# A change to a kernel

A Trainium2 kernel in raw Bass. Each change is traced through the code before it is run; then its result is given, and at the end why.

## The inputs

The reference program's inputs, by name, type and shape:

~~~text
x: float32 [6250, 96]
src: int32 [100000]
dst: int32 [100000]
edge_attr_32: float32 [100000, 32]
edge_weight: float32 [100000]
L0_gnn_mW1: float32 [128, 96]
L0_gnn_mb1: float32 [96]
L0_gnn_mW2: float32 [96, 96]
L0_gnn_mb2: float32 [96]
L0_gnn_gW1: float32 [128, 96]
L0_gnn_gb1: float32 [96]
L0_gnn_gW2: float32 [96, 1]
L0_gnn_gb2: float32 [1]
L0_gnn_uW1: float32 [192, 96]
L0_gnn_ub1: float32 [96]
L0_gnn_uW2: float32 [96, 96]
L0_gnn_ub2: float32 [96]
L0_gnn_ln_g: float32 [96]
L0_gnn_ln_b: float32 [96]
L1_gnn_W: float32 [96, 96]
L1_gnn_b: float32 [96]
~~~

## The kernel

This version passes the check below.

~~~python
import concourse.bass as bass
from concourse import mybir
from contextlib import ExitStack
P = 128
N, E = 6250, 100000
ND, ED = 96, 32
TG = 8
GE = TG * P
TURNS = -(-E // (2 * GE))
NG = 2 * TURNS
NT = NG * TG
NB = -(-N // P)
NP = NB * P
W = 80
NW = -(-NP // W)
AW = NP + 2 * W
VC = ND + 2
HC = 2 * ND
SLOTS = 4
PAIRS = TURNS // 2
LAG = 2
SQUASH_AFTER = 1
EPS = 1e-5
ROOT_SEED = float(0x5F3759DF)
assert ND + ED == P and NB == TURNS == 2 * PAIRS + 1
def gnn_kernel(nc, t, out):
    fp32, i32, bf16 = mybir.dt.float32, mybir.dt.int32, mybir.dt.bfloat16
    ALU = mybir.AluOpType
    ACT = mybir.ActivationFunctionType
    AX = mybir.AxisListType.X
    ds = bass.ds
    x1s_table = nc.dram_tensor("x1s_table", [NP, ND], fp32, kind="Internal").ap()
    ctx = ExitStack()
    with ctx:
        def sb(name, shape, dt=fp32):
            return ctx.enter_context(nc.sbuf_tensor(name, shape, dt))
        def sem(name):
            return ctx.enter_context(nc.semaphore(name))
        ident = sb("ident", [P, P])
        before = sb("before", [P, NG])
        ones = sb("ones", [P, P])
        ones_b = sb("ones_b", [P, P], bf16)
        iota_w = sb("iota_w", [P, W])
        iota_i = sb("iota_i", [P, W], i32)
        win_i = sb("win_i", [P, NW], i32)
        win_off = sb("win_off", [P, NW])
        due_i = sb("due_i", [P, 1], i32)
        due = sb("due", [P, 1])
        pick_w = sb("pick_w", [P, 1])
        w1 = sb("w1", [P, HC])
        b1 = sb("b1", [3, 2, HC])
        b1_rest = sb("b1_rest", [3, 2, HC])
        b1_part = sb("b1_part", [3, 2, HC])
        b1_sum = sb("b1_sum", [3, 2, HC])
        b1_hi = sb("b1_hi", [3, 2, HC], bf16)
        b1_split = sb("b1_split", [P, 2, HC], bf16)
        gw2 = sb("gw2", [P, ND])
        gb2 = sb("gb2", [P, 1])
        half_gb2 = sb("half_gb2", [P, 1])
        mw2 = sb("mw2", [ND + 1, ND])
        uw1x = sb("uw1x", [ND + 1, ND])
        uw1a = sb("uw1a", [ND, ND])
        uw2 = sb("uw2", [ND + 1, ND])
        w_gcn = sb("w_gcn", [ND, ND])
        ln_g = sb("ln_g", [P, ND])
        ln_b = sb("ln_b", [P, ND])
        b_gcn = sb("b_gcn", [P, ND])
        dst_rows = sb("dst_rows", [NG, GE], i32)
        lo = sb("lo", [NG, 1])
        hi = sb("hi", [NG, 1])
        reach = sb("reach", [NG, 1])
        crossed = sb("crossed", [NG, NW])
        extra = sb("extra", [NG, 1])
        spread = sb("spread", [NG, 3 * NG + 1])
        lo_all = sb("lo_all", [P, NG])
        steer = sb("steer", [1, 3 * NG + 1], i32)
        dst_i = sb("dst_i", [P, NT], i32)
        dst_rel = sb("dst_rel", [P, NT])
        weight = sb("weight", [P, NT])
        x_t = sb("x_t", [ND + 1, NP])
        x_nat = sb("x_nat", [P, NB, ND])
        x1b = sb("x1b", [P, NB, ND])
        dinv = sb("dinv", [P, NB])
        acc1 = sb("acc1", [VC, AW])
        acc2 = sb("acc2", [ND, AW])
        idx = [sb(f"idx{v}", [P, TG], i32) for v in range(SLOTS)]
        rows = [sb(f"rows{v}", [P, TG, ND]) for v in range(SLOTS)]
        feat = [sb(f"feat{u}", [P, GE]) for u in range(2)]
        hid = [sb(f"hid{u}", [P, TG, HC]) for u in range(2)]
        vals = [sb(f"vals{u}", [P, TG, VC]) for u in range(2)]
        hot = [sb(f"hot{u}", [P, TG, W]) for u in range(2)]
        logit = [sb(f"logit{u}", [P, TG]) for u in range(2)]
        squash = [sb(f"squash{u}", [P, TG]) for u in range(2)]
        prod = sb("prod", [P, TG, ND])
        far_rel = sb("far_rel", [P, TG])
        far_hot = sb("far_hot", [P, TG, W])
        agg_t = sb("agg_t", [ND, P])
        upd_t = sb("upd_t", [ND + 1, P])
        wsum = sb("wsum", [P, P])
        h = sb("h", [P, ND])
        h_g = sb("h_g", [P, ND])
        h2 = sb("h2", [P, ND])
        h2_c = sb("h2_c", [P, ND])
        xs = sb("xs", [P, ND])
        y = sb("y", [P, ND])
        stats = sb("stats", [P, 2, 6])
        mv = sb("mv", [P, 2, 2])
        rin = sb("rin", [P, 3])
        root = sb("root", [P, 3])
        step = sb("step", [P, 3])
        deg = sb("deg", [P, 1])
        def psum(name):
            return ctx.enter_context(nc.psum_tensor(name, [P, 512], fp32))
        ps_xt = [psum(f"ps_xt{k}") for k in range(2)]
        ps_hid = [psum(f"ps_hid{k}") for k in range(2)]
        ps_win = [psum(f"ps_win{k}") for k in range(2)]
        ps_bt = psum("ps_bt")
        ps_bn = psum("ps_bn")
        s_win_in = sem("s_win_in")
        s_dst = sem("s_dst")
        s_w1 = sem("s_w1")
        s_wts = sem("s_wts")
        s_nodes = sem("s_nodes")
        s_const = sem("s_const")
        s_fill = sem("s_fill")
        s_chain = sem("s_chain")
        s_spread = sem("s_spread")
        s_bcast = sem("s_bcast")
        s_steer = sem("s_steer")
        s_bias = sem("s_bias")
        s_idx = [sem(f"s_idx{v}") for v in range(SLOTS)]
        s_edge = [sem(f"s_edge{u}") for u in range(2)]
        s_rows = [sem(f"s_rows{v}") for v in range(SLOTS)]
        s_xt = sem("s_xt")
        s_feat = sem("s_feat")
        s_pre = sem("s_pre")
        s_gelu = sem("s_gelu")
        s_logit = sem("s_logit")
        s_squash = sem("s_squash")
        s_vals = sem("s_vals")
        s_win = sem("s_win")
        s_acc = sem("s_acc")
        s_far_hot = sem("s_far_hot")
        s_far_win = sem("s_far_win")
        s_wsum = sem("s_wsum")
        s_agg = sem("s_agg")
        s_aggc = sem("s_aggc")
        s_upre = sem("s_upre")
        s_ugelu = sem("s_ugelu")
        s_upd = sem("s_upd")
        s_updr = sem("s_updr")
        s_xs = sem("s_xs")
        s_xst = sem("s_xst")
        s_xstc = sem("s_xstc")
        s_xsw = sem("s_xsw")
        s_idx2 = [sem(f"s_idx2{v}") for v in range(SLOTS)]
        s_rows2 = [sem(f"s_rows2{v}") for v in range(SLOTS)]
        s_hot2 = sem("s_hot2")
        s_win2 = [sem(f"s_win2{u}") for u in range(2)]
        s_acc2 = sem("s_acc2")
        s_far_hot2 = sem("s_far_hot2")
        s_far_win2 = sem("s_far_win2")
        s_sum2 = sem("s_sum2")
        s_fin = sem("s_fin")
        s_finr = sem("s_finr")
        s_y = sem("s_y")
        s_out = sem("s_out")
        def at(eng, place):
            return place if isinstance(place, int) else eng.snap(place)
        def wait(eng, s, count):
            if not isinstance(count, int) or count > 0:
                eng.wait_ge(s, count)
        def run_pass(eng, step_fn, block_a=None, block_b=None, lag_b=LAG + 1, close=None, finish=None):
            def second_part(b):
                if block_b is not None:
                    block_b(b)
            def turn(k, q, easy):
                i = 2 * k + q
                if not (isinstance(i, int) and i == 0):
                    step_fn(k, 2 * q, easy, None)
                if easy and not (isinstance(i, int) and i < lag_b):
                    second_part(i - lag_b)
                step_fn(k, 2 * q + 1, easy, None if not easy or (isinstance(i, int) and i < LAG) else i - LAG)
            step_fn(0, 0, True, None)
            eng.wait_ge(s_steer, 1)
            hard = eng.value_load(steer[0:1, 3 * NG:3 * NG + 1], min_val=0, max_val=NG * NW)
            with eng.If(hard < 1):
                for i in range(4):
                    turn(i // 2, i % 2, True)
                with eng.Fori(2, PAIRS) as k:
                    turn(k, 0, True)
                    turn(k, 1, True)
                turn(PAIRS, 0, True)
                if close is not None:
                    close(True)
                for b in range(TURNS - lag_b, NB - LAG - 1):
                    second_part(b)
                if block_a is not None:
                    for b in range(NB - LAG, NB):
                        block_a(b)
                        second_part(b - 1)
                    second_part(NB - 1)
                if finish is not None:
                    finish()
            with eng.Else():
                turn(0, 0, False)
                turn(0, 1, False)
                with eng.Fori(1, PAIRS) as k:
                    turn(k, 0, False)
                    turn(k, 1, False)
                turn(PAIRS, 0, False)
                if close is not None:
                    close(False)
                if block_a is not None:
                    block_a(0)
                    with eng.Fori(1, NB) as b:
                        block_a(b)
                        second_part(b - 1)
                    second_part(NB - 1)
                if finish is not None:
                    finish()
        def spaced(items):
            return items + [None] * (TG // 2 - len(items))
        src_view = t["src_t"].rearrange("p (g c) -> p g c", g=NG)
        edge_view = t["edge_t"].rearrange("f (g c) -> f g c", g=NG)
        x1s_view = x1s_table.rearrange("(b p) c -> p b c", p=P)
        out_view = out.rearrange("(b p) c -> p b c", p=P)
        def flat(ap):
            return ap.rearrange("p a b -> p (a b)")
        WTS = [(w1[:, 0:ND], t["mW1"]), (w1[:, ND:HC], t["gW1"]),
               (b1[:, 0, 0:ND], t["mb1_3"]), (b1[:, 0, ND:HC], t["gb1_3"]),
               (b1[:, 1, 0:ND], t["mb1_3"]), (b1[:, 1, ND:HC], t["gb1_3"]),
               (gw2[:, :], t["gW2"]), (gb2[:, :], t["gb2"]),
               (mw2[0:ND, :], t["mW2"]), (mw2[ND:ND + 1, :], t["mb2"]),
               (uw1x[0:ND, :], t["uW1"][0:ND, :]), (uw1x[ND:ND + 1, :], t["ub1"]),
               (uw1a[:, :], t["uW1"][ND:HC, :]),
               (uw2[0:ND, :], t["uW2"]), (uw2[ND:ND + 1, :], t["ub2"]),
               (w_gcn[:, :], t["W"]), (ln_g[:, :], t["ln_g"]), (ln_b[:, :], t["ln_b"]),
               (b_gcn[:, :], t["b"])]
        N_W1 = 6
        W1_LANDED, WTS_LANDED = 16 * N_W1, 16 * (len(WTS) - N_W1)
        block = ctx.enter_context(nc.Block())
        @block.sync
        def _(sp):
            def load_idx(g, v, sems):
                sp.dma_start(idx[v][:, :], src_view[:, ds(g, 1), :].rearrange("p o c -> p (o c)")).then_inc(sems[v], 16)
            def load1(k, v, easy, b):
                if isinstance(k, int) and k == 0:
                    return
                g = at(sp, SLOTS * k + v)
                sp.wait_ge(s_xt, 2 * g - 6)
                load_idx(g, v, s_idx)
            load_idx(0, 0, s_idx)
            load_idx(1, 1, s_idx)
            sp.dma_start(dst_rows[:, :], t["dst_rows"]).then_inc(s_win_in, 16)
            sp.dma_start(feat[0][ND:P, :], edge_view[:, 0, :]).then_inc(s_edge[0], 16)
            for dst, src in WTS[:N_W1]:
                sp.dma_start(dst, src).then_inc(s_w1, 16)
            load_idx(2, 2, s_idx)
            load_idx(3, 3, s_idx)
            sp.dma_start(dst_i[:, :], t["dst_t"]).then_inc(s_dst, 16)
            sp.dma_start(weight[:, :], t["weight_t"]).then_inc(s_dst, 16)
            for dst, src in WTS[N_W1:]:
                sp.dma_start(dst, src).then_inc(s_wts, 16)
            sp.dma_start(feat[1][ND:P, :], edge_view[:, 1, :]).then_inc(s_edge[1], 16)
            sp.dma_start(x_t[:, :], t["x_t"]).then_inc(s_nodes, 16)
            sp.dma_start(x_nat[:, :, :], t["x_nat"].rearrange("(b p) c -> p b c", p=P)).then_inc(s_nodes, 16)
            run_pass(sp, load1)
            def load2(k, v, easy, b):
                g = at(sp, SLOTS * k + v)
                if isinstance(k, int) and k == 0:
                    sp.wait_ge(s_xt, 2 * (NG - (NG - 1 - v) % SLOTS))
                else:
                    sp.wait_ge(s_win2[v % 2], 2 * k + v // 2 - 1)
                load_idx(g, v, s_idx2)
            run_pass(sp, load2)
        @block.gpsimd
        def _(pool):
            def gathers(landed, v, table, idx_sem, rows_sem, known):
                pool.wait_ge(*known)
                pool.wait_ge(idx_sem[v], landed)
                for k in range(TG):
                    nc.gpsimd.indirect_dma_start(
                        out=rows[v][:, k, :], out_offset=None, in_=table,
                        in_offset=bass.IndirectOffsetOnAxis(ap=idx[v][:, k:k + 1], axis=0)).then_inc(rows_sem[v], 16)
            def const(ins):
                ins.then_inc(s_const, 1)
                return 1
            n_const = 0
            gathers(16, 0, t["x_nat"], s_idx, s_rows, (s_idx[0], 16))
            n_const += const(nc.gpsimd.memset(ident[:, :], 0.0))
            n_const += const(nc.gpsimd.memset(ones[:, :], 1.0))
            n_const += const(nc.gpsimd.memset(ones_b[:, :], 1.0))
            n_const += const(nc.gpsimd.iota(iota_i[:, :], [[1, W]], base=0, channel_multiplier=0))
            n_const += const(nc.gpsimd.iota(win_i[:, :], [[W, NW]], base=0, channel_multiplier=0))
            n_const += const(nc.gpsimd.iota(due_i[:, :], [[0, 1]], base=-P * (LAG - 1), channel_multiplier=P // 2))
            pool.wait_ge(s_const, n_const)
            n_const += const(nc.gpsimd.affine_select(out=ident[:, :], in_=ident[:, :], compare_op=ALU.not_equal, fill=1.0,
                                                     base=0, pattern=[[-1, P]], channel_multiplier=1))
            n_const += const(nc.gpsimd.affine_select(out=before[:, :], in_=ones[:, 0:NG], compare_op=ALU.is_gt, fill=0.0,
                                                     base=0, pattern=[[1, NG]], channel_multiplier=-1))
            n_const += const(nc.gpsimd.affine_select(out=pick_w[:, :], in_=ones[:, 0:1], compare_op=ALU.is_gt, fill=0.0,
                                                     base=-ND, pattern=[[0, 1]], channel_multiplier=1))
            assert n_const == N_CONST
            for v in range(1, SLOTS):
                gathers(16, v, t["x_nat"], s_idx, s_rows, (s_idx[v], 16))
            with pool.Fori(32, 16 * PAIRS + 1, 16) as landed:
                for v in range(SLOTS):
                    gathers(landed, v, t["x_nat"], s_idx, s_rows, (s_idx[v], 16))
            for v in range(NG - SLOTS * PAIRS):
                gathers(16 * (PAIRS + 1), v, t["x_nat"], s_idx, s_rows, (s_idx[v], 16))
            pool.wait_ge(s_xsw, 16 * NB)
            with pool.Fori(16, 16 * PAIRS + 1, 16) as landed:
                for v in range(SLOTS):
                    gathers(landed, v, x1s_table, s_idx2, s_rows2, (s_xsw, 16 * NB))
            for v in range(NG - SLOTS * PAIRS):
                gathers(16 * (PAIRS + 1), v, x1s_table, s_idx2, s_rows2, (s_xsw, 16 * NB))
        @block.tensor
        def _(pe):
            pe.wait_ge(s_const, N_CONST)
            pe.wait_ge(s_spread, 1)
            nc.tensor.matmul(ps_bn[:, 0:3 * NG + 1], ones[0:NG, :], spread[:, :], start=True, stop=True).then_inc(s_bcast, 1)
            def window(g, u, easy, lhs, rws, acc_sem, win_sem, far_hot_sem, far_win_sem):
                wait(pe, acc_sem, g - 1)
                for k in range(TG):
                    mm = nc.tensor.matmul(ps_win[u][0:rws, 0:W], lhs[:, k, :], hot[u][:, k, :],
                                          start=(k == 0), stop=(k == TG - 1))
                mm.then_inc(win_sem, 1)
                if easy:
                    return
                more = pe.value_load(steer[0:1, ds(NG + g, 1)], min_val=0, max_val=NW - 1)
                with pe.If(more > 0):
                    done = pe.value_load(steer[0:1, ds(2 * NG + g, 1)], min_val=0, max_val=NW * NG)
                    with pe.Fori(1, more + 1) as w:
                        pe.wait_ge(far_hot_sem, done + w)
                        for k in range(TG):
                            mm = nc.tensor.matmul(ps_win[u][0:rws, 0:W], lhs[:, k, :], far_hot[:, k, :],
                                                  start=(k == 0), stop=(k == TG - 1))
                        mm.then_inc(far_win_sem, 1)
            def window1(g, u, easy):
                pe.wait_ge(s_vals, g + 1)
                window(g, u, easy, vals[u], VC, s_acc, s_win, s_far_hot, s_far_win)
            def transposes(k, v):
                g = SLOTS * k + v
                pe.wait_ge(s_rows[v], 16 * TG * (k + 1))
                for m in range(TG):
                    if m % 4 == 0:
                        wait(pe, s_feat, 2 * g - 1 + m // 4)
                    mm = nc.tensor.transpose(ps_xt[m // 4][0:ND, P * (m % 4):P * (m % 4 + 1)], rows[v][:, m, :], ident[:, :])
                    if m % 4 == 3:
                        mm.then_inc(s_xt, 1)
            def step1(k, v, easy, b):
                g, u = SLOTS * k + v, v % 2
                if isinstance(g, int) and g == 0:
                    transposes(0, 0)
                if not (isinstance(g, int) and g == NG - 1):
                    transposes(k + (v + 1) // SLOTS, (v + 1) % SLOTS)
                beside = [] if b is None else [lambda: agg(b), None, lambda: upd_in(b), lambda: upd_out(b)]
                for j, also in enumerate(spaced(beside)):
                    if j == 0:
                        if isinstance(g, int) and g == 0:
                            pe.wait_ge(s_w1, W1_LANDED)
                            pe.wait_ge(s_bias, 1)
                        pe.wait_ge(s_edge[u], 16 * (2 * k + v // 2 + 1))
                    if j % 2 == 0:
                        pe.wait_ge(s_feat, 2 * g + j // 2 + 1)
                    wait(pe, s_gelu, 4 * g + j - 1)
                    nc.tensor.matmul(ps_hid[j % 2][:, 0:2 * HC], ones_b[:, :], flat(b1_split[:, :, :]), start=True, stop=False)
                    for q in range(2):
                        m = 2 * j + q
                        mm = nc.tensor.matmul(ps_hid[j % 2][:, HC * q:HC * (q + 1)], feat[u][:, P * m:P * (m + 1)], w1[:, :],
                                              start=False, stop=(q == 1))
                    mm.then_inc(s_pre, 1)
                    if also is not None:
                        also()
                if not (isinstance(g, int) and g == 0):
                    window1(g - 1, 1 - u, easy)
            def close1(easy):
                window1(NG - 1, 1, easy)
            def agg(b):
                if isinstance(b, int) and b >= NB - LAG:
                    pe.wait_ge(s_acc, NG)
                else:
                    pe.wait_ge(s_acc, 2 * b + 2 * LAG)
                if isinstance(b, int) and b == 0:
                    pe.wait_ge(s_wts, WTS_LANDED)
                    pe.wait_ge(s_nodes, 32)
                    pe.wait_ge(s_fill, 1)
                wait(pe, s_xstc, b - 1)
                nc.tensor.matmul(ps_bt[0:ND, 0:P], mw2[:, :], acc1[0:ND + 1, ds(P * b, P)], start=True, stop=True).then_inc(s_agg, 1)
            def upd_in(b):
                pe.wait_ge(s_aggc, b + 1)
                nc.tensor.matmul(ps_bt[0:ND, P:2 * P], uw1x[:, :], x_t[:, ds(P * b, P)], start=True, stop=False)
                nc.tensor.matmul(ps_bt[0:ND, P:2 * P], uw1a[:, :], agg_t[:, :], start=False, stop=True).then_inc(s_upre, 1)
                wait(pe, s_updr, b)
                pe.wait_ge(s_wsum, b + 1)
                nc.tensor.matmul(ps_bn[:, ND:ND + 1], wsum[ND:VC, :], pick_w[ND:VC, :], start=True, stop=True)
            def upd_out(b):
                pe.wait_ge(s_ugelu, b + 1)
                nc.tensor.matmul(ps_bn[:, 0:ND], upd_t[:, :], uw2[:, :], start=True, stop=True).then_inc(s_upd, 1)
            def block1a(b):
                agg(b)
                upd_in(b)
                upd_out(b)
            def block1b(b):
                wait(pe, s_xstc, b)
                pe.wait_ge(s_xs, b + 1)
                nc.tensor.transpose(ps_bt[0:ND, 2 * P:3 * P], xs[:, :], ident[:, :]).then_inc(s_xst, 1)
            run_pass(pe, step1, block1a, block1b, LAG + 2, close=close1)
            def step2(k, v, easy, b):
                g, u = SLOTS * k + v, v % 2
                pe.wait_ge(s_rows2[v], 16 * TG * (k + 1))
                pe.wait_ge(s_hot2, g + 1)
                window(g, u, easy, rows[v], ND, s_acc2, s_win2[u], s_far_hot2, s_far_win2)
                if b is not None:
                    block2(b)
            def block2(b):
                pe.wait_ge(s_sum2, b + 1)
                wait(pe, s_finr, b)
                nc.tensor.matmul(ps_bn[:, 0:ND], agg_t[:, :], w_gcn[:, :], start=True, stop=True).then_inc(s_fin, 1)
            run_pass(pe, step2, block2)
        @block.scalar
        def _(act):
            def copy_rows(g, u):
                for m in range(2):
                    act.wait_ge(s_xt, 2 * g + m + 1)
                    nc.scalar.activation(feat[u][0:ND, 4 * P * m:4 * P * (m + 1)], ps_xt[m][0:ND, :], ACT.Copy).then_inc(s_feat, 1)
            def step1(k, v, easy, b):
                g, u = SLOTS * k + v, v % 2
                if isinstance(g, int) and g == 0:
                    copy_rows(0, 0)
                if not (isinstance(g, int) and g == NG - 1):
                    copy_rows(g + 1, 1 - u)
                wait(act, s_vals, g - 1)
                beside = [] if b is None else [lambda: copy_sums(b), None, lambda: upd_gelu(b)]
                for j, also in enumerate(spaced(beside)):
                    act.wait_ge(s_pre, 4 * g + j + 1)
                    nc.scalar.activation(flat(hid[u][:, 2 * j:2 * j + 2, :]), ps_hid[j % 2][:, 0:2 * HC], ACT.Gelu).then_inc(s_gelu, 1)
                    if j == SQUASH_AFTER and not (isinstance(g, int) and g == 0):
                        squash1(g - 1, 1 - u)
                    if also is not None:
                        also()
                if not (isinstance(g, int) and g >= NG - 2):
                    act.dma_start(feat[u][ND:P, :], edge_view[:, ds(g + 2, 1), :].rearrange("p o c -> p (o c)")).then_inc(s_edge[u], 16)
            def squash1(g, u):
                act.wait_ge(s_logit, g + 1)
                nc.scalar.activation(squash[u][:, :], logit[u][:, :], ACT.Tanh, bias=half_gb2[:, :], scale=0.5).then_inc(s_squash, 1)
            def close1(easy):
                squash1(NG - 1, 1)
            def copy_sums(b):
                wait(act, s_upd, b)
                act.wait_ge(s_agg, b + 1)
                nc.scalar.activation(agg_t[:, :], ps_bt[0:ND, 0:P], ACT.Copy).then_inc(s_aggc, 1)
                nc.scalar.activation(wsum[ND:VC, :], acc1[ND:VC, ds(P * b, P)], ACT.Copy).then_inc(s_wsum, 1)
            def upd_gelu(b):
                act.wait_ge(s_upre, b + 1)
                nc.scalar.activation(upd_t[0:ND, :], ps_bt[0:ND, P:2 * P], ACT.Gelu).then_inc(s_ugelu, 1)
            def block1a(b):
                copy_sums(b)
                upd_gelu(b)
            def block1b(b):
                b = at(act, b)
                act.wait_ge(s_xs, b + 1)
                act.dma_start(x1s_view[:, ds(b, 1), :], xs[:, :].rearrange("p (o c) -> p o c", o=1)).then_inc(s_xsw, 16)
                act.wait_ge(s_xst, b + 1)
                nc.scalar.activation(acc2[:, ds(P * b, P)], ps_bt[0:ND, 2 * P:3 * P], ACT.Copy).then_inc(s_xstc, 1)
            run_pass(act, step1, block1a, block1b, LAG + 2, close=close1)
            def step2(k, v, easy, b):
                if b is not None:
                    block2(b)
            def block2(b):
                if isinstance(b, int) and b >= NB - LAG:
                    act.wait_ge(s_acc2, NG)
                else:
                    act.wait_ge(s_acc2, 2 * b + 2 * LAG)
                wait(act, s_fin, b)
                nc.scalar.activation(agg_t[:, :], acc2[:, ds(P * b, P)], ACT.Copy).then_inc(s_sum2, 1)
            def block2b(b):
                b = at(act, b)
                act.wait_ge(s_y, b + 1)
                act.dma_start(out_view[:, ds(b, 1), :], y[:, :].rearrange("p (o c) -> p o c", o=1)).then_inc(s_out, 16)
            run_pass(act, step2, block2, block2b)
            act.wait_ge(s_out, 16 * NB)
        @block.vector
        def _(dve):
            nc.vector.memset(b1_split[:, :, :], 0.0)
            nc.vector.memset(acc2[:, NP:AW], 0.0)
            nc.vector.memset(rin[:, :], 1.0)
            nc.vector.memset(upd_t[ND:ND + 1, :], 1.0).then_inc(s_fill, 1)
            chain = [0]
            def link(ins):
                chain[0] += 1
                ins.then_inc(s_chain, 1)
                dve.wait_ge(s_chain, chain[0])
            dve.wait_ge(s_win_in, 16)
            nc.vector.tensor_reduce(lo[:, :], dst_rows[:, :], AX, ALU.min)
            link(nc.vector.tensor_reduce(hi[:, :], dst_rows[:, :], AX, ALU.max))
            link(nc.vector.tensor_tensor(reach[:, :], hi[:, :], lo[:, :], ALU.subtract))
            dve.wait_ge(s_const, N_CONST)
            nc.vector.tensor_copy(iota_w[:, :], iota_i[:, :])
            nc.vector.tensor_copy(due[:, :], due_i[:, :])
            link(nc.vector.tensor_copy(win_off[:, :], win_i[:, :]))
            link(nc.vector.tensor_scalar(crossed[:, 1:NW], win_off[0:NG, 1:NW], reach[:, :], None, ALU.is_le))
            link(nc.vector.tensor_reduce(extra[:, :], crossed[:, 1:NW], AX, ALU.add))
            nc.vector.tensor_scalar(spread[:, 0:NG], ident[0:NG, 0:NG], lo[:, :], None, ALU.mult)
            nc.vector.tensor_scalar(spread[:, NG:2 * NG], ident[0:NG, 0:NG], extra[:, :], None, ALU.mult)
            nc.vector.scalar_tensor_tensor(spread[:, 3 * NG:3 * NG + 1], lo[:, :], due[0:NG, :], extra[:, :],
                                           ALU.is_lt, ALU.add)
            nc.vector.tensor_scalar(spread[:, 2 * NG:3 * NG], before[0:NG, :], extra[:, :], None, ALU.mult).then_inc(s_spread, 1)
            dve.wait_ge(s_bcast, 1)
            nc.vector.tensor_copy(steer[0:1, :], ps_bn[0:1, 0:3 * NG + 1])
            link(nc.vector.tensor_copy(lo_all[:, :], ps_bn[:, 0:NG]))
            dve.wait_ge(s_dst, 32)
            link(nc.vector.tensor_tensor(dst_rel[:, :].rearrange("p (g k) -> p g k", k=TG),
                                         dst_i[:, :].rearrange("p (g k) -> p g k", k=TG),
                                         lo_all[:, :].rearrange("p (g o) -> p g o", o=1).to_broadcast([P, NG, TG]),
                                         ALU.subtract))
            dve.wait_ge(s_w1, W1_LANDED)
            rest = b1
            for k in range(3):
                link(nc.vector.tensor_copy(b1_hi[:, :, :], rest[:, :, :]))
                link(nc.vector.tensor_scalar(b1_part[:, :, :], b1_hi[:, :, :], ident[0:3, k:k + 1], None, ALU.mult))
                if k == 0:
                    link(nc.vector.tensor_copy(b1_sum[:, :, :], b1_part[:, :, :]))
                else:
                    link(nc.vector.tensor_tensor(b1_sum[:, :, :], b1_sum[:, :, :], b1_part[:, :, :], ALU.add))
                link(nc.vector.tensor_tensor(b1_rest[:, :, :], rest[:, :, :], b1_hi[:, :, :], ALU.subtract))
                rest = b1_rest
            link(nc.vector.tensor_copy(b1_split[0:3, :, :], b1_sum[:, :, :]))
            nc.vector.memset(step[:, 0:1], 0.0).then_inc(s_bias, 1)
            dve.wait_ge(s_wts, WTS_LANDED)
            link(nc.vector.tensor_scalar(half_gb2[:, :], gb2[:, :], 0.5, None, ALU.mult))
            nc.vector.memset(step[:, 1:2], 0.0).then_inc(s_steer, 1)
            nc.vector.memset(acc1[:, :], 0.0)
            def over_window(ap):
                return ap.rearrange("p (k o) -> p k o", o=1).to_broadcast([P, TG, W])
            def one_hot(place, rel):
                return nc.vector.tensor_tensor(
                    place[:, :, :], over_window(rel),
                    iota_w[:, :].rearrange("p (o w) -> p o w", o=1).to_broadcast([P, TG, W]), ALU.is_equal)
            def weigh_hot(place, g):
                return nc.vector.tensor_tensor(place[:, :, :], place[:, :, :], over_window(weight[:, ds(TG * g, TG)]), ALU.mult)
            def take_window(acc, rws, g, u, easy, win_sem, win_count, acc_sem, far_hot_sem, far_win_sem, weigh):
                first_node = dve.value_load(steer[0:1, ds(g, 1)], min_val=0, max_val=NP - 1)
                nc.vector.drain()
                dve.wait_ge(win_sem, win_count)
                added = nc.vector.tensor_tensor(acc[0:rws, ds(first_node, W)], acc[0:rws, ds(first_node, W)],
                                                ps_win[u][0:rws, 0:W], ALU.add)
                if easy:
                    added.then_inc(acc_sem, 1)
                    return
                more = dve.value_load(steer[0:1, ds(NG + g, 1)], min_val=0, max_val=NW - 1)
                with dve.If(more > 0):
                    done = dve.value_load(steer[0:1, ds(2 * NG + g, 1)], min_val=0, max_val=NW * NG)
                    with dve.Fori(1, more + 1) as w:
                        nc.vector.drain()
                        nc.vector.tensor_scalar(far_rel[:, :], dst_rel[:, ds(TG * g, TG)], win_off[:, ds(w, 1)], None,
                                                ALU.subtract)
                        nc.vector.drain()
                        if weigh:
                            one_hot(far_hot, far_rel[:, :])
                            nc.vector.drain()
                            weigh_hot(far_hot, g).then_inc(far_hot_sem, 1)
                        else:
                            one_hot(far_hot, far_rel[:, :]).then_inc(far_hot_sem, 1)
                        dve.wait_ge(far_win_sem, done + w)
                        node = nc.s_assert_within(dve.snap(first_node + w * W), 0, AW - W)
                        nc.vector.tensor_tensor(acc[0:rws, ds(node, W)], acc[0:rws, ds(node, W)],
                                                ps_win[u][0:rws, 0:W], ALU.add)
                nc.vector.drain()
                nc.vector.memset(far_rel[:, 0:1], 0.0).then_inc(acc_sem, 1)
            def rsqrt(a, z):
                v, r, s = rin[:, a:z], root[:, a:z], step[:, a:z]
                nc.vector.drain()
                nc.vector.tensor_scalar(s.bitcast(i32), v.bitcast(i32), 1, None, ALU.logical_shift_right)
                nc.vector.drain()
                nc.vector.tensor_scalar(r.bitcast(i32), s.bitcast(i32), -1.0, ROOT_SEED, ALU.mult, ALU.add)
                for _ in range(3):
                    nc.vector.drain()
                    nc.vector.scalar_tensor_tensor(s, r, -0.5, r, ALU.mult, ALU.mult)
                    nc.vector.drain()
                    nc.vector.tensor_tensor(s, s, v, ALU.mult)
                    nc.vector.drain()
                    nc.vector.scalar_tensor_tensor(r, s, 1.5, r, ALU.add, ALU.mult)
                nc.vector.drain()
            def window1(g, u, easy):
                take_window(acc1, VC, g, u, easy, s_win, g + 1, s_acc, s_far_hot, s_far_win, False)
            def gate1(g, u):
                dve.wait_ge(s_squash, g + 1)
                nc.vector.tensor_scalar(vals[u][:, :, ND:ND + 1], squash[u][:, :].rearrange("p (k o) -> p k o", o=1),
                                        0.5, 0.5, ALU.mult, ALU.add)
                nc.vector.drain()
                nc.vector.tensor_tensor(vals[u][:, :, 0:ND], hid[u][:, :, 0:ND],
                                        vals[u][:, :, ND:ND + 1].to_broadcast([P, TG, ND]), ALU.mult).then_inc(s_vals, 1)
            def step1(k, v, easy, b):
                g, u = SLOTS * k + v, v % 2
                if not (isinstance(g, int) and g < 2):
                    window1(g - 2, u, easy)
                one_hot(hot[u], dst_rel[:, ds(TG * g, TG)])
                nc.vector.tensor_copy(vals[u][:, :, ND + 1:VC], weight[:, ds(TG * g, TG)].rearrange("p (k o) -> p k o", o=1))
                if not (isinstance(g, int) and g == 0):
                    gate1(g - 1, 1 - u)
                dve.wait_ge(s_gelu, 4 * g + 4)
                nc.vector.tensor_tensor(prod[:, :, :], hid[u][:, :, ND:HC],
                                        gw2[:, :].rearrange("p (o c) -> p o c", o=1).to_broadcast([P, TG, ND]), ALU.mult)
                nc.vector.drain()
                nc.vector.tensor_reduce(logit[u][:, :], prod[:, :, :], AX, ALU.add).then_inc(s_logit, 1)
                if b is not None:
                    block1a(b)
            def close1(easy):
                window1(NG - 2, 0, easy)
                gate1(NG - 1, 1)
                window1(NG - 1, 1, easy)
            def block1(b, first, second):
                here, last = ds(b, 1), ds(b - 1, 1)
                row = lambda a, where: a[:, where, :].rearrange("p o c -> p (o c)")
                nc.vector.drain()
                if second:
                    nc.vector.bn_stats(stats[:, 1, :], h2[:, :])
                if first:
                    if isinstance(b, int) and b == 0:
                        dve.wait_ge(s_nodes, 32)
                    dve.wait_ge(s_upd, b + 1)
                    nc.vector.tensor_tensor(h[:, :], row(x_nat, here), ps_bn[:, 0:ND], ALU.add)
                    nc.vector.tensor_scalar(deg[:, :], ps_bn[:, ND:ND + 1], 1.0, 0.0, ALU.add, ALU.is_gt)
                    nc.vector.tensor_scalar(rin[:, 2:3], ps_bn[:, ND:ND + 1], 1.0, 1e-30, ALU.add, ALU.max).then_inc(s_updr, 1)
                    nc.vector.tensor_tensor(row(x1b, here), row(x_nat, here), ln_b[:, :], ALU.add)
                    nc.vector.drain()
                    nc.vector.bn_stats(stats[:, 0, :], h[:, :])
                nc.vector.drain()
                if first:
                    nc.vector.bn_aggr(mv[:, 0, :], stats[:, 0, :])
                if second:
                    nc.vector.bn_aggr(mv[:, 1, :], stats[:, 1, :])
                nc.vector.drain()
                lo_col, hi_col = (0 if first else 1), (2 if second else 1)
                nc.vector.tensor_scalar(rin[:, lo_col:hi_col].rearrange("p (k o) -> p k o", o=1),
                                        mv[:, lo_col:hi_col, 1:2], EPS, None, ALU.add)
                if first:
                    nc.vector.scalar_tensor_tensor(h_g[:, :], h[:, :], mv[:, 0, 0:1], ln_g[:, :], ALU.subtract, ALU.mult)
                if second:
                    nc.vector.tensor_scalar(h2_c[:, :], h2[:, :], mv[:, 1, 0:1], None, ALU.subtract)
                rsqrt(lo_col, 3 if first else 2)
                if second:
                    wait(dve, s_xst, b - 1)
                    wait(dve, s_xsw, 16 * b - 16)
                    nc.vector.tensor_scalar(xs[:, :], h2_c[:, :], root[:, 1:2], dinv[:, last], ALU.mult,
                                            ALU.mult).then_inc(s_xs, 1)
                    nc.vector.scalar_tensor_tensor(row(x1b, last), h2_c[:, :], root[:, 1:2], b_gcn[:, :], ALU.mult, ALU.add)
                if first:
                    nc.vector.tensor_tensor(dinv[:, here], root[:, 2:3], deg[:, :], ALU.mult)
                    nc.vector.scalar_tensor_tensor(h2[:, :], h_g[:, :], root[:, 0:1], row(x1b, here), ALU.mult, ALU.add)
            def block1a(b):
                block1(b, True, not (isinstance(b, int) and b == 0))
            def finish1():
                block1(NB, False, True)
            run_pass(dve, step1, block1a, close=close1, finish=finish1)
            dve.wait_ge(s_xstc, NB)
            def step2(k, v, easy, b):
                g, u = SLOTS * k + v, v % 2
                one_hot(hot[u], dst_rel[:, ds(TG * g, TG)])
                nc.vector.drain()
                weigh_hot(hot[u], g).then_inc(s_hot2, 1)
                if not (isinstance(g, int) and g == 0):
                    take_window(acc2, ND, g - 1, 1 - u, easy, s_win2[1 - u], 2 * k + v // 2 + u, s_acc2, s_far_hot2, s_far_win2, True)
                if b is not None:
                    block2(b)
            def close2(easy):
                take_window(acc2, ND, NG - 1, 1, easy, s_win2[1], TURNS, s_acc2, s_far_hot2, s_far_win2, True)
            def block2(b):
                here = ds(b, 1)
                nc.vector.drain()
                dve.wait_ge(s_fin, b + 1)
                nc.vector.scalar_tensor_tensor(h[:, :], ps_bn[:, 0:ND], dinv[:, here], x1b[:, here, :].rearrange("p o c -> p (o c)"),
                                               ALU.mult, ALU.add).then_inc(s_finr, 1)
                nc.vector.drain()
                nc.vector.bn_stats(stats[:, 0, :], h[:, :])
                nc.vector.drain()
                nc.vector.bn_aggr(mv[:, 0, :], stats[:, 0, :])
                nc.vector.drain()
                nc.vector.tensor_scalar(rin[:, 0:1], mv[:, 0, 1:2], EPS, None, ALU.add)
                rsqrt(0, 1)
                wait(dve, s_out, 16 * b)
                nc.vector.tensor_scalar(y[:, :], h[:, :], mv[:, 0, 0:1], root[:, 0:1], ALU.subtract, ALU.mult).then_inc(s_y, 1)
            run_pass(dve, step2, block2, close=close2)
N_CONST = 9
def kernel(**inputs):
    import numpy as np
    import concourse.bacc as bacc
    from concourse import mybir as mb
    from concourse.bass_utils import run_bass_kernel_spmd
    a = {k.replace("L0_gnn_", "").replace("L1_gnn_", ""): np.asarray(v) for k, v in inputs.items()}
    EPAD = NT * P
    def by_tile(v, fill):
        full = np.full((EPAD,), fill, v.dtype)
        full[:E] = v
        return full.reshape(NT, P).T
    x = np.zeros((NP, ND), np.float32)
    x[:N] = a["x"]
    edge = np.zeros((EPAD, ED), np.float32)
    edge[:E] = a["edge_attr_32"]
    dst = np.full((EPAD,), N, np.int32)
    dst[:E] = a["dst"]
    rep = lambda v, n=P: np.broadcast_to(v.reshape(1, -1), (n, v.size))
    arrays = {
        "x_t": np.concatenate([x.T, np.ones((1, NP), np.float32)]),
        "x_nat": x,
        "src_t": by_tile(a["src"].astype(np.int32), 0),
        "dst_t": by_tile(a["dst"].astype(np.int32), N),
        "dst_rows": dst.reshape(NG, GE),
        "weight_t": by_tile(a["edge_weight"], 0),
        "edge_t": edge.T,
        "mW1": a["mW1"], "gW1": a["gW1"], "mb1_3": rep(a["mb1"], 3), "gb1_3": rep(a["gb1"], 3),
        "gW2": rep(a["gW2"]), "gb2": rep(a["gb2"]),
        "mW2": a["mW2"], "mb2": a["mb2"].reshape(1, ND),
        "uW1": a["uW1"], "ub1": a["ub1"].reshape(1, ND), "uW2": a["uW2"], "ub2": a["ub2"].reshape(1, ND),
        "W": a["W"], "ln_g": rep(a["ln_g"]), "ln_b": rep(a["ln_b"]), "b": rep(a["b"]),
    }
    arrays = {f"in_{k}": np.ascontiguousarray(v) for k, v in arrays.items()}
    nc = bacc.Bacc("TRN2", target_bir_lowering=False, num_devices=1)
    t = {k[3:]: nc.dram_tensor(k, v.shape, mb.dt.from_np(v.dtype), kind="ExternalInput").ap() for k, v in arrays.items()}
    out = nc.dram_tensor("out_nodes", (NP, ND), mb.dt.float32, kind="ExternalOutput").ap()
    gnn_kernel(nc, t, out)
    r = run_bass_kernel_spmd(nc, [arrays], core_ids=[0])
    return r.results[0]["out_nodes"][:N]
~~~

## The check

Each version is built for the chip and then run in the instruction-level simulator with its race detector on. The run must end, and the outputs must be finite and agree with the reference within bounds. A version can fail by a data race, a semaphore race, a deadlock, NaN or inf, wrong values, a read of memory that it has not written, or a refusal by the build. The simulator fills memory that was never written with NaN and refuses most reads of bytes that still belong to an earlier tile.

## Change 1, to the kernel above

~~~diff
--- before.py
+++ after.py
@@ -19,7 +19,7 @@
 SLOTS = 4
 PAIRS = TURNS // 2
 LAG = 2
-SQUASH_AFTER = 1
+SQUASH_AFTER = 0
 EPS = 1e-5
 ROOT_SEED = float(0x5F3759DF)
 assert ND + ED == P and NB == TURNS == 2 * PAIRS + 1
@@ -170,17 +170,19 @@
         def wait(eng, s, count):
             if not isinstance(count, int) or count > 0:
                 eng.wait_ge(s, count)
-        def run_pass(eng, step_fn, block_a=None, block_b=None, lag_b=LAG + 1, close=None, finish=None):
+        def run_pass(eng, step_fn, block_a=None, block_b=None, lag_b=LAG + 1, beside=1, close=None, finish=None):
             def second_part(b):
                 if block_b is not None:
                     block_b(b)
+            lag_a = LAG + 1 - beside
             def turn(k, q, easy):
                 i = 2 * k + q
+                block = None if not easy or (isinstance(i, int) and i < lag_a) else i - lag_a
                 if not (isinstance(i, int) and i == 0):
-                    step_fn(k, 2 * q, easy, None)
+                    step_fn(k, 2 * q, easy, None if beside else block)
+                step_fn(k, 2 * q + 1, easy, block if beside else None)
                 if easy and not (isinstance(i, int) and i < lag_b):
                     second_part(i - lag_b)
-                step_fn(k, 2 * q + 1, easy, None if not easy or (isinstance(i, int) and i < LAG) else i - LAG)
             step_fn(0, 0, True, None)
             eng.wait_ge(s_steer, 1)
             hard = eng.value_load(steer[0:1, 3 * NG:3 * NG + 1], min_val=0, max_val=NG * NW)
@@ -196,7 +198,7 @@
                 for b in range(TURNS - lag_b, NB - LAG - 1):
                     second_part(b)
                 if block_a is not None:
-                    for b in range(NB - LAG, NB):
+                    for b in range(NB - lag_a, NB):
                         block_a(b)
                         second_part(b - 1)
                     second_part(NB - 1)
@@ -600,13 +602,13 @@
                 nc.vector.tensor_copy(vals[u][:, :, ND + 1:VC], weight[:, ds(TG * g, TG)].rearrange("p (k o) -> p k o", o=1))
                 if not (isinstance(g, int) and g == 0):
                     gate1(g - 1, 1 - u)
+                if b is not None:
+                    block1a(b)
                 dve.wait_ge(s_gelu, 4 * g + 4)
                 nc.vector.tensor_tensor(prod[:, :, :], hid[u][:, :, ND:HC],
                                         gw2[:, :].rearrange("p (o c) -> p o c", o=1).to_broadcast([P, TG, ND]), ALU.mult)
                 nc.vector.drain()
                 nc.vector.tensor_reduce(logit[u][:, :], prod[:, :, :], AX, ALU.add).then_inc(s_logit, 1)
-                if b is not None:
-                    block1a(b)
             def close1(easy):
                 window1(NG - 2, 0, easy)
                 gate1(NG - 1, 1)
@@ -654,7 +656,7 @@
                 block1(b, True, not (isinstance(b, int) and b == 0))
             def finish1():
                 block1(NB, False, True)
-            run_pass(dve, step1, block1a, close=close1, finish=finish1)
+            run_pass(dve, step1, block1a, beside=0, close=close1, finish=finish1)
             dve.wait_ge(s_xstc, NB)
             def step2(k, v, easy, b):
                 g, u = SLOTS * k + v, v % 2
~~~

### Trace

1. The hunks, in the diff's order.
 - `SQUASH_AFTER` goes 1 → 0. ACT runs `squash1(g - 1, 1 - u)` after j = 0 of its step; this touches `logit`, `squash`, `s_logit` and `s_squash`.
 - `run_pass` gains `beside=1` and `lag_a = LAG + 1 - beside`. The block argument goes to the odd step (beside 1) or to the even one (beside 0).
 - In `turn`, `second_part(i - lag_b)` moves from between the two steps to after the odd step. This concerns every caller with a `block_b`: PE and ACT in pass 1, ACT in pass 2.
 - The tail loop of `block_a` starts at `NB - lag_a`.
 - DVE `step1` calls `block1a(b)` after `gate1` and before the `s_gelu` wait, no longer after the logit.
 - The DVE pass-1 call gets `beside=0`. No shape, tile or bank changes.

2. Block positions in pass 1, with group g = 2i or 2i + 1 in turn i. For PE and ACT, `beside` stays 1 and lag_a = 2, so block b sits in turn b + 2, odd step g = 2b + 5. For DVE, lag_a = 3, so block b sits in turn b + 3, even step g = 2b + 6. With NB = 49 and 49 turns, DVE runs b = 0..45 in turns 3..48 and the tail loop `range(NB - lag_a, NB)` gives 46, 47, 48. PE and ACT run 0..46 in turns and then 47, 48. Each block is covered exactly once.

3. Squash timing. Does the earlier `squash1` wait on something that needs later ACT work? It waits `s_logit` ≥ g, which DVE signals in its step g - 1 after `dve.wait_ge(s_gelu, 4 * (g-1) + 4)`, that is 4g. ACT has made 4g gelu increments by the end of step g - 1. The wait can be met. The earlier `squash` value is consumed by `gate1(g - 1)` under `s_squash` ≥ g, and the next write of the same `squash[u]` comes two groups later, behind a logit that follows that gate on DVE. This place closes.

4. DVE block at its new place. `block1(b)` waits `s_upd` ≥ b + 1 at g = 2b + 6. PE signals it in j = 3 of step 2b + 5, after `s_ugelu`, which ACT signals in j = 2 of step 2b + 5. Does either need DVE beyond step 2b + 6? PE's `agg(b)` waits `s_acc` ≥ 2b + 4, met by `window1(2b + 3)` at the start of DVE step 2b + 5. `upd_in(b)` waits `s_updr` ≥ b, met by DVE block b - 1 at step 2b + 4. Neither does. The temporaries `h`, `mv`, `rin` and `root` are disjoint from `prod`, `logit` and `vals`, so the swap in order inside the step changes no data.

5. Positions of `second_part` on PE. `run_pass(pe, step1, block1a, block1b, LAG + 2, close=close1)` has lag_b = 4, so `block1b(b')` belongs to turn b' + 4. Formerly it came before the odd step 2b' + 9; now it comes after it. `block1b(0)` belongs to turn 4, after step 9. Its own wait is `s_xs` ≥ 1, which DVE signals in block 1 (second half) at step 8. That wait alone can be met by a PE that has passed step 8.

6. What reads the results of `block1b` inside the odd step? PE's `agg(b)` has `wait(pe, s_xstc, b - 1)`. The only increment of `s_xstc` is in ACT's `block1b`: `nc.scalar.activation(acc2[:, ds(P * b, P)], ps_bt[0:ND, 2 * P:3 * P], ACT.Copy).then_inc(s_xstc, 1)`, behind `act.wait_ge(s_xst, b + 1)`. `s_xst` is incremented only by the PE transpose in `block1b`.
 First trips:
 - turn 2, step 5: `agg(0)`, count -1, a Python int, skipped.
 - turn 3, step 7: `agg(1)`, count 0, skipped.
 - turn 4, step 9: `agg(2)`. Here k = 2 is the first trip of `eng.Fori(2, PAIRS)`, so i = 2k, b = 2k - 2 = 2 and the wait is `s_xstc` ≥ 1.

7. Is the increment to 1 reachable before step 9 ends? It needs ACT `block1b(0)`, which needs `s_xst` ≥ 1, which needs PE `block1b(0)`. In the new `turn`, `step_fn(k, 2 * q + 1, easy, block if beside else None)` comes first and `second_part(i - lag_b)` second. With i = 4, `second_part(0)` stands behind step 9 in PE's stream, and the wait stands inside step 9 after its j = 0 matmuls. PE therefore waits for an ACT copy that waits for a PE transpose not yet reached. PE cannot go past its own wait.
 In the old order `block1b(0)` preceded step 9, so `agg(2)` could be satisfied.

8. Does ACT offer another way out? ACT also reaches `block1b(0)` only after its own step 9, where j = 1 waits `act.wait_ge(s_pre, 4 * g + j + 1)` = 38. PE's j = 0 of step 9 brings `s_pre` to 37, and 38 would come after `agg(2)`. ACT stops too. DVE reaches step 9 and stops at `gate1(8)` or at `s_gelu` ≥ 40: ACT can give only 37. All streams end up waiting.

9. Is the easy branch the one taken? In the hard branch `block` is None and `second_part` is skipped in turns. The closing `Fori` runs `block_a(b)` then `second_part(b - 1)`, so `agg(b)` follows `block1b(b - 2)` and its wait can be met. The branch is chosen by `hard < 1`. Groups hold 1024 edges over 6250 nodes with 100000 edges, 16 per node, so destinations in sorted order span about 64 nodes, under W = 80. `due` is 64g - 128, while `lo` is near 64g. The host code does not sort `dst`, and the printed text does not show the data; the windowed layout is built for sorted destinations, for which the easy branch is the expected one.

10. Remaining places. ACT in pass 2 uses `block2b` with lag_b = 3: `block2b(i - 3)` now follows `block2(i - 2)` of the same turn. `block2(b)` waits `s_fin` ≥ b, PE gives that from `block2(b - 1)`, which waits `s_finr` ≥ b - 1 from DVE `block2(b - 2)`. DVE's `y` for b - 2 waits `s_out` ≥ 16(b - 2), given by `block2b(b - 3)` in the turn before. No cycle there. Before turn 4 of pass 1 no new unordered access appears: `xs`, `ps_bt` and `acc2` keep their `s_xs`, `s_xst` and `s_xstc` waits, and `ps_bn` keeps `s_upd` and `s_updr`. The Trainium skill's hang page names unsatisfiable semaphore waits as a usual kernel-level cause, and this is one.

11. Weighing. The fault of steps 6 to 8 does not depend on timing: on the easy branch PE waits for `s_xstc` ≥ 1 in `agg(2)` while the transpose that leads to it is later in the same stream. Nothing found comes earlier. Only an input taking the hard branch would avoid it. The forecast is a deadlock in pass 1, turn 4, step 9.

Verdict before the run: it deadlocks (chance of passing: 3 in 100).

### Result

The version deadlocked.

~~~text
DeadlockException: Deadlock detected!
simulate(): machine quiescent with 7 timeline(s) still parked — deadlock:
  Core 0: ACT waits for PE, PE waits for ACT.
  The program has branches, so an instruction said to be still to come may never run.
  Core 0: ACT is stuck at I-3594 (Activation, kernel.py:455): s_agg (Sem134) is 2 and must be >= 3. PE I-1277 (Matmult, kernel.py:392) would add 1, but comes 1 instruction after I-7913, where PE is stuck; 6 more instructions would add to it.
  Core 0: PE is stuck at I-7913 (FusedRegOps, just before kernel.py:392): s_xstc (Sem142) is 0 and must be >= 1. ACT I-3642 (Activation, kernel.py:468) would add 1, but comes 16 instructions after I-3594, where ACT is stuck; 8 more instructions would add to it.
  Core 0: PL is stuck at I-556 (RegisterMove, just before kernel.py:285): s_idx3 (Sem115) is 48 and must be >= 64. SP I-154 (DMACopy, kernel.py:248) adds 16 on each pass of its loop, and SP is stuck in that loop at I-7884; 1 more instruction would add to it.
  Core 0: SP is stuck at I-7884 (FusedRegOps, just before kernel.py:248): s_xt (Sem122) is 22 and must be >= 24. PE I-1175 (Matmult, kernel.py:351) adds 1 on each pass of its loop, and PE is stuck in that loop at I-7913; 25 more instructions would add to it.
  Core 0: DVE is stuck at I-4697 (TensorTensor, kernel.py:608): s_gelu (Sem125) is 37 and must be >= 40. ACT I-3545 (Activation, kernel.py:440) adds 1 on each pass of its loop, and ACT is stuck in that loop at I-3594; 59 more instructions would add to it.
~~~

## Trying a fix

Steps 6 and 7 found it: PE stands in `agg(2)` with `s_xstc` 0, needing 1. Step 8 names the wrong ACT stop: `copy_sums(2)` has `s_agg` 2, needing 3. The fix puts `second_part` before the odd step again; agg's count, which guards `ps_bt`, stays.

~~~diff
--- before.py
+++ after.py
@@ -181,7 +181,7 @@
                 if not (isinstance(i, int) and i == 0):
                     step_fn(k, 2 * q, easy, None if beside else block)
-                step_fn(k, 2 * q + 1, easy, block if beside else None)
                 if easy and not (isinstance(i, int) and i < lag_b):
                     second_part(i - lag_b)
+                step_fn(k, 2 * q + 1, easy, block if beside else None)
             step_fn(0, 0, True, None)
             eng.wait_ge(s_steer, 1)
~~~

`block1b(0)` now precedes step 9 on PE and ACT, so `s_xstc` reaches 1 before `agg(2)`. The new risk is `s_xs`: DVE's later block signals count b + 1 only in step 2b + 8. That point needs `s_upd` b + 2 from PE step 2b + 7 and the squash of ACT step 2b + 8, both ahead of `block1b(b)`. The tail blocks 46 to 48 also close. A pass is expected. Chance of passing: 92 in 100.

The patched version passed the check.

The pass confirms that `block1b` ahead of the odd step frees `agg`; the patched version was not run on a chip. The patch cures the fault and keeps `SQUASH_AFTER` 0 and DVE's later block, neither tested alone. It gives up the later `second_part`, in pass 2 too, where step 10 found no cycle. "only in step 2b + 8" fails for b = 45 to 48, whose `xs` comes in DVE's tail.

## Why change 1 failed

The rule comes from the code: a wait must not stand ahead of the instruction in the same stream on which its increment depends, even when the increment comes through another engine. In the passing kernel `second_part` before the odd step kept that order. `SQUASH_AFTER` has no part. A chip would be harmed too: the unsatisfiable wait holds on every schedule of the easy branch.

The trace in hindsight. The forecast before the first run was right, and steps 6 and 7 decided it.

Step 8 is false on where ACT stops: "j = 1 waits" for 38. `copy_sums(2)` comes first, after j = 0, at `act.wait_ge(s_agg, b + 1)`.

Step 10 is false in "given by `block2b(b - 3)` in the turn before": `block2(b)` is in turn b + 2 and `block2b(b - 3)` in turn b, two turns earlier. No cycle follows either way.

Step 9 rested on unprinted data being sorted. The stall at `agg(2)` confirms the easy branch. DVE at `s_gelu` 37, needing 40, settles step 8's alternative: `gate1(8)` had passed.

To carry over. When a stage in a software-pipelined turn moves past another on the same engine, recompute every wait count by which the stage now ahead waits for the stage now behind, including through another engine, at the first trip where the count is positive and again in the tail.
